# A change to a kernel

A Trainium2 kernel in raw Bass. Each change is traced through the code before it is run; then its result is given, and at the end why.

## The inputs

The reference program's inputs, by name, type and shape:

~~~text
x: float32 [3125, 128]
src: int32 [100000]
dst: int32 [100000]
edge_type_200: int32 [100000]
L0_gnn_rel_embed: float32 [200, 128]
L0_gnn_W_r1: float32 [128, 128]
L0_gnn_W_sl1: float32 [128, 128]
L0_gnn_W_el1: float32 [128, 128]
L0_gnn_W_r2: float32 [128, 128]
L0_gnn_W_sl2: float32 [128, 128]
L0_gnn_W_el2: float32 [128, 128]
L1_gnn_Wqk: float32 [128, 128]
L1_gnn_bqk: float32 [128]
L1_gnn_Wv: float32 [128, 128]
L1_gnn_bv: float32 [128]
L1_gnn_Wo: float32 [128, 128]
L1_gnn_bo: float32 [128]
L1_gnn_gamma: float32 [128]
L1_gnn_beta: float32 [128]
~~~

## The kernel

This version passes the check below. Parts that the changes do not touch are left out, as marked.

~~~python
from contextlib import ExitStack
import numpy as np
import concourse.bass as bass
from concourse import mybir
F32 = mybir.dt.float32
F16 = mybir.dt.float16
BF16 = mybir.dt.bfloat16
I32 = mybir.dt.int32
ALU = mybir.AluOpType
ACT = mybir.ActivationFunctionType
AX = mybir.AxisListType
N = 3125
E = 100000
D = 128
RELS = 200
NP = 125
NB = N // NP
TILES = E // NP
RH = 2
RL = RELS // RH
PL = NB + RH
EPS = 1e-5
SLOPE = (1.0 / 8.0 + 1.0 / 3.0) / 2.0
ROUND = 1.5 * 2.0**23
ROWS = 100
GT = 4
RT = TILES // ROWS
GROUPS = TILES // GT
PAD = 19
NS = N + PAD
LO = 126
LINES = ((0, 0), (15, -493), (32, -449), (50, -365))
BATCHES = (tuple((4, w) for w in (2, 3, 3, 3, 4, 4, 4, 5, 5, 5, 5, 6, 6, 6, 7, 7, 7, 7, 8, 8))
           + tuple((3, w) for w in (8, 9, 9, 9, 9, 10, 10, 10, 10, 11, 11, 11, 11, 11, 12, 12, 12, 12, 13, 13,
                                    14, 14, 14, 14, 14, 14, 15, 15, 15, 16, 16, 16, 16, 16, 16, 17, 17, 17, 17, 17)))
LONG = 20
WM = BATCHES[-1][1]
ONE_BANK = 95
SPANS = (18, 36)
def first_group(b):
    return sum(n for n, _ in BATCHES[:b])
def width(g):
    b = 0
    while first_group(b + 1) <= g:
        b += 1
    return BATCHES[b][1]
def start(g, t):
    a, b = LINES[t]
    return max(0, round((2 * a * g + b) / 1024)) if t else 0
def reach(g):
    w = width(g)
    assert all(start(g, t + 1) <= start(g, t) + w for t in range(GT - 1))
    return start(g, GT - 1) + w
assert all(reach(g) <= SPANS[g >= ONE_BANK] for g in range(GROUPS))
def view(base, at, rows, cols, dt):
    size = {F32: 4, I32: 4, F16: 2, BF16: 2}[dt]
    v = base[0:rows, at // 4:(at + cols * size) // 4]
    return v if dt == F32 else v.bitcast(dt)
def one_hot_bytes(b):
    n, w = BATCHES[b]
    return n * GT * (2 * LO + (NB * w + w % 2) + RH * w) * 2
HALF = tuple(max(one_hot_bytes(b) for b in range(len(BATCHES)) if b % 2 == 0 and (b < LONG) == early) for early in (True, False))
RING = max(b % 2 * HALF[b >= LONG] + one_hot_bytes(b) for b in range(len(BATCHES)))
def ring(work, b):
    n, w = BATCHES[b]
    tiles = n * GT
    at = b % 2 * HALF[b >= LONG]
    lo = view(work, at, NP, tiles * 2 * LO + 2, F16)
    at += tiles * 2 * LO * 2
    mw = NB * w + w % 2
    m = view(work, at, NP, tiles * mw, F16).rearrange("p (t c) -> p t c", t=tiles)
    at += tiles * mw * 2
    r = view(work, at, NP, tiles * RH * w, F16).rearrange("p (t c) -> p t c", t=tiles)
    return lo, m, r
def planes_of(g):
    return ((0, 0, PL),) if g < ONE_BANK else ((0, 0, 14), (1, 14, PL))
def within(nc, v, most):
    return nc.s_assert_within(v, 0, most, skip_runtime_bounds_check_because="the fields are clamped before they are packed")
LB = 2
CHUNKS = -(-NB // LB)
READY = (58, 82, 100, 115, 128, 140, 151, 162, 171, 180, 189, 197, 200)
FIRST_SLOT = 66
KEY_AT, X_AT, PART_AT, HEAD = 2112, 2500, 2760, 500
KEY_TILES = 48
MOVED = 44
KEY_GROUP, PART_GROUP, HEAD_CHUNK = 156, 165, 6
DIRECT = 10
def blocks_of(c):
    return min(LB, NB - c * LB)
def batch_of(g):
    b = 0
    while first_group(b + 1) <= g:
        b += 1
    return b
def plan():
    slots = [[] for _ in range(GROUPS + 1)]
    for c in range(CHUNKS):
        s0 = FIRST_SLOT if c == 0 else READY[c] + 3
        s1 = READY[c + 1] + 1 if c + 1 < CHUNKS else GROUPS
        s0, s1 = min(s0, GROUPS), min(s1, GROUPS)
        slots[s0].append(("own", c, 0))
        for j in range(NB):
            slots[s0 + 1 + (s1 - s0) * j // (NB + 1) if s0 < GROUPS else GROUPS].append(("sum", c, j))
        slots[s1].append(("self", c, 0))
        slots[s1].append(("rest", c, 0))
        slots[min(GROUPS, s1 + 2)].append(("agg", c, 0))
    at = {}
    for g, steps in enumerate(slots):
        for kind, c, j in steps:
            at[kind, c] = g
    assert all(at["agg", c] <= at["own", c + 1] for c in range(CHUNKS - 1))
    return slots, at
PARTS_B = NB * 3 * D * 2
HN_B = NB * D * 4
WORK = 41840 + 512
ORDER2 = tuple(range(2, CHUNKS - 1)) + (1, 0, CHUNKS - 1)
MOST_STEP = 25
def places_of_layers(work):
    found = {}
    at = 0
    def place(name, rows, cols, dt=F32, begin=None):
        nonlocal at
        at = at if begin is None else begin
        found[name] = view(work, at, rows, cols, dt)
        at += cols * {F32: 4, I32: 4, F16: 2, BF16: 2}[dt]
        at += -at % 4
        assert at <= WORK, name
    place("rel_parts", RL, RH * 3 * D, BF16, RING)
    place("wr", D, D)
    place("ws", D, 2 * D)
    place("ht", D, LB * NP)
    place("t1", NP, LB * D)
    place("t2", NP, LB * D)
    place("iota_h", NP, NB * WM + WM % 2, F16)
    place("carry", 128, 2 * 28, F16)
    place("places", 1, GROUPS, I32)
    place("ones_h", RL, 2, F16)
    place("degs", NP, NB)
    place("half", NP, 1)
    place("hn", 128, NB * D, F32, 0)
    place("parts", NP, NB * 3 * D, BF16)
    place("h_t2", D, LB * NP)
# ... lines 143 to 164 left out
def messages(nc, ctx, T, src, dst, rel, x, rel_embed, weights1, weights2, wqk_d, bqk_d, h_dram, h1_dram, heads, x2, h3):
    flat, counts, work, ident_h, small = T["counts_flat"], T["counts"], T["work"], T["ident_h"], T["small"]
    flat_b = flat[:, :].bitcast(BF16).rearrange("p (h d) -> p h d", d=NS)
    flat_f = flat[:, :].bitcast(F32).rearrange("p (h d) -> p h d", d=NS // 2)
    def sem(name):
        return ctx.enter_context(nc.semaphore(name))
    local = ExitStack()
    psum = local.enter_context(nc.psum_tensor("sums", [128, 8, 512], F32))
    key_ps = psum.rearrange("p (k b) c -> p k (b c)", b=2)
    P = places_of_layers(work)
# ... lines 175 to 179 left out
    def place(plane, at, rows, cols, dt):
        cells = cols * {F32: 2, I32: 2, F16: 1}[dt]
        v = flat[0:rows, plane * NS + at:plane * NS + at + cells]
        return v if dt == F16 else v.bitcast(dt)
    EDGES = E // ROWS
    dst_i, src_i, rel_i = (place(5 + a, 100, ROWS, EDGES, I32) for a in range(3))
# ... lines 186 to 194 left out
    def tiny(cols, dt=F32):
        nonlocal small_at
        small_at += 2 * cols
        return place(16, small_at - 2 * cols, ROWS, cols, dt)
    base, tb, nx, starts = (tiny(RT) for _ in range(4))
    group_i = tiny(RT, I32)
    gb, after, room, limit, least, w_c = (tiny(2) for _ in range(6))
# ... lines 202 to 211 left out
    def parts1(c):
        at = PART_AT if c < HEAD_CHUNK else 0
        return flat_b[0:NP, 0:NB, at:at + 3 * D].rearrange("p j (s f) -> p j s f", s=3)
    def key_plane(b):
        return b // 3 if b < LONG else 7 + (b - LONG) // 4
    def keys_of(b):
        t = BATCHES[b][0] * GT
        if b < MOVED:
            piece = counts[0:NP, key_plane(b), KEY_AT:KEY_AT + 8 * KEY_TILES].rearrange("p (a t k) -> p a t k", a=2, k=4)
            i = (b % 3 if b < LONG else (b - LONG) % 4) * t
            return piece[:, 0, i:i + t, :], piece[:, 1, i:i + t, :]
        piece = counts[0:NP, b - MOVED, 3 * D:3 * D + 8 * t].rearrange("p (a t k) -> p a t k", a=2, k=4)
        return piece[:, 0], piece[:, 1]
    KEY_PIECES = ((0, 1, 48, 0), (1, 5, 48, 48), (6, 1, 32, 288), (7, 10, 48, 320))
    def key_copy(k, piece):
        p0, n, t, t0 = KEY_PIECES[piece]
        out = counts[0:NP, p0:p0 + n, KEY_AT:KEY_AT + 8 * KEY_TILES].rearrange("p n (a t k) -> p n a t k", a=2, k=4)
        out = out[:, :, k % 2, 0:t, k // 2 * 2:k // 2 * 2 + 2]
        got = key_ps[0:NP, k, t0:t0 + n * t].rearrange("p (n t) -> p n t", n=n)[:, :, :, None].broadcast_to([NP, n, t, 2])
        return out, got
# ... lines 232 to 243 left out
    own_done, ht_out, self_done, self_taken, sums_done, agg_out, agg_done = (
        sem("m_" + n) for n in ("own_done", "ht_out", "self_done", "self_taken", "sums_done", "agg_out", "agg_done"))
    iso_set, norm_set, y_step, y_done, h1_out = (sem("m_" + n) for n in ("iso_set", "norm_set", "y_step", "y_done", "h1_out"))
    put_out, parts_moved, keys_moved, heads_in = (sem(n) for n in ("put_out", "parts_moved", "keys_moved", "heads_in"))
    hn_in = [sem(f"hn_in{i}") for i in range(4)]
    rounded2, parts2_ready = sem("rounded2"), sem("parts2_ready")
    slots, at_slot = plan()
    PIECES2 = ((0, 5), (5, 10), (10, 15), (15, 20), (20, 22), (22, 24), (24, 25))
    assert PIECES2[3][1] == DIRECT * LB
    piece_of = lambda j: next(i for i, (j0, j1) in enumerate(PIECES2) if j < j1)
    SCALED = 34
    ROUNDS = ((40, 45, 50, 55, 60), (48, 53, 58, 63, 68))
    RESTS = ((12, 13, 14, 16, 17), (14, 15, 16, 18, 19))
    R = {n: sem("r_" + n) for n in ("begin", "edges", "ramp", "prep", "hot", "used", "block_sum", "block_out", "again", "deg", "deg_step",
                                    "root", "hn_in", "rounded", "parts", "turned", "turned_out", "summed", "summed_out", "self", "el", "agg",
                                    "step", "chunk", "rounded2", "parts2")}
    r_at = HN_B
    def r_place(rows, cols, dt):
        nonlocal r_at
        v = view(work, r_at, rows, cols, dt)
        r_at += cols * 4
        assert r_at <= PARTS_B + HN_B
        return v
# ... lines 267 to 276 left out
    PLANES = ((0, NB, node, NP), (NB, PL, kind, RL))
    FULL = NB // LB
    r_chunks = lambda eng, f: (f(0, LB), eng_loop(eng, f), f(FULL, NB - FULL * LB))
    def eng_loop(eng, f):
        with eng.Fori(1, FULL) as c:
            f(c, LB)
    def again_sp(sp):
        sp.wait_ge(R["begin"], 1)
        with nc.allow_non_contiguous_dma("the second path loads the edges one by one"):
            for t, v in ((node_i, src), (dest_i, dst), (type_i, rel)):
                sp.dma_start(t, v.rearrange("(t p) -> p t", p=NP)).then_inc(R["edges"], 16)
        sp.dma_start(hn[0:NP, :], h_dram).then_inc(R["hn_in"], 16)
    def again_pool(pool):
        pool.wait_ge(R["begin"], 1)
        pool.iota(ramp_i, pattern=[[1, NP]], base=0, channel_multiplier=0).then_inc(R["ramp"], 1)
    def again_pe(pe):
# ... lines 293 to 308 left out
        def chunk(c, nb):
# ... lines 310 to 331 left out
            for b in range(nb):
                last = pe.matmul(r_agg[:, b, :], r_aggt[:, b * NP:(b + 1) * NP], wr, start=True, stop=True)
            last.then_inc(R["agg"], 1)
        r_chunks(pe, chunk)
        pe.wait_ge(R["parts2"], 10)
# ... lines 337 to 345 left out
        def chunk(c, nb):
            act.wait_ge(R["turned"], c + 1)
            act.copy(r_ht[:, 0:nb * NP], r_h[:, 0:nb * NP]).then_inc(R["turned_out"], 1)
            act.wait_ge(R["summed"], c + 1)
            act.copy(r_aggt[:, 0:nb * NP], r_g[:, 0:nb * NP]).then_inc(R["summed_out"], 1)
            act.wait_ge(R["self"], c + 1)
            for b in range(nb):
                act.mul(t1[:, b, :], r_self[:, b, 1, :], iso[:, bass.ds(c * LB + b, 1)]).then_inc(R["el"], 1)
# ... lines 354 to 360 left out
    def again_dve(dve):
# ... lines 362 to 392 left out
        def split(rounded, ready):
            for i in range(5):
                v = slice(5 * i, 5 * i + 5)
                dve.wait_ge(R[rounded], 2 * i + 1)
                dve.tensor_tensor(hn_n[:, v, :], hn_n[:, v, :], parts[:, v, 0, :], ALU.subtract).then_inc(R[ready], 1)
                dve.wait_ge(R[rounded], 2 * i + 2)
                dve.tensor_tensor(parts[:, v, 2, :], hn_n[:, v, :], parts[:, v, 1, :], ALU.subtract).then_inc(R[ready], 1)
        split("rounded", "parts")
        def chunk(c, nb):
            per = 2 * LB
            dve.wait_ge(R["el"], c * LB + nb)
            for b in range(nb):
                dve.scalar_tensor_tensor(t1[:, b, :], r_self[:, b, 0, :], some[:, bass.ds(c * LB + b, 1)], t1[:, b, :], ALU.mult, ALU.add).then_inc(R["step"], 1)
            dve.wait_ge(R["agg"], c + 1)
            dve.wait_ge(R["step"], c * per + nb)
            for b in range(nb):
                dve.scalar_tensor_tensor(t1[:, b, :], r_agg[:, b, :], norm[:, bass.ds(c * LB + b, 1)], t1[:, b, :], ALU.mult, ALU.add).then_inc(R["step"], 1)
            dve.wait_ge(R["step"], c * per + 2 * nb)
            t = t1[:, 0:nb, :]
            dve.scalar_tensor_tensor(hn_n[:, bass.ds(c * LB, nb), :], t, SLOPE, t, ALU.mult, ALU.max).then_inc(R["chunk"], 1)
# ... lines 413 to 421 left out
    L = {n: sem("l2_" + n) for n in ("wts", "ident", "turned", "turned_out", "summed", "summed_out", "self", "el", "agg", "step", "chunk", "x_in",
                                     "last_in", "x2_ready", "x2_out", "x2_last", "h3_ready", "h3_out", "h3_last", "var", "root", "h3_turned",
                                     "h3_t_out", "qk", "power")}
    LAST = CHUNKS - 1
    cells = lambda c: slice(c * LB * NP, c * LB * NP + blocks_of(c) * NP)
    x_of = lambda i: x_last if i == LAST else xc
    by_block = lambda v, c: v[cells(c), :].rearrange("(b p) f -> p b f", p=NP)
    with nc.Block() as block:
        @block.sync
        def _(sp):
# ... lines 432 to 446 left out
            def store(c):
                sp.wait_ge(y_done, c + 1)
                sp.dma_start(h1_dram[:, c * LB * D:(c + 1) * LB * D], t1.rearrange("p b f -> p (b f)")).then_inc(h1_out, 16)
            store(0)
# ... lines 451 to 463 left out
            for i in range(5):
                v = slice(5 * i, 5 * i + 5)
                sp.dma_start(counts[0:NP, v, 0:3 * D], counts[0:NP, v, PART_AT:PART_AT + 3 * D]).then_inc(parts_moved, 16)
            for c in range(3, DIRECT):
                store(c)
            sp.wait_ge(ring_free, len(BATCHES))
            sp.wait_ge(h1_out, 16 * DIRECT)
            for i, (j0, j1) in enumerate(PIECES2[:4]):
                sp.dma_start(hn[0:NP, j0 * D:j1 * D], h1_dram[:, j0 * D:j1 * D]).then_inc(hn_in[i], 16)
# ... lines 473 to 481 left out
            with sp.If_ne(flag, 0):
                sp.wait_ge(heads_in, 16 * 5)
                again_sp(sp)
                sp.wait_ge(R["parts2"], 10)
            sp.wait_ge(put, 2 * GROUPS)
            sp.wait_ge(agg_done, CHUNKS)
            for t, v in zip((wr, ws[:, 0:D], ws[:, D:]), weights2):
# ... lines 489 to 491 left out
            sp.dma_start(x_last, by_block(x, LAST)).then_inc(L["last_in"], 16)
            sp.wait_ge(y_done, CHUNKS)
            for i, c in enumerate(ORDER2[:-1]):
                if i:
# ... lines 496 to 511 left out
        def _(pool):
            steps = [0]
            def link(ins):
                steps[0] += 1
                ins.then_inc(pool_step, 1)
                pool.wait_ge(pool_step, steps[0])
            def by_group(tile, values):
                link(pool.memset(tile, values[-1][1]))
                for (_, v), (g, _) in reversed(list(zip(values, values[1:]))):
                    link(pool.affine_select(out=tile, in_=tile, compare_op=ALU.is_ge, fill=float(v), base=-g,
                                            pattern=[[1, 2]], channel_multiplier=2))
# ... lines 523 to 559 left out
            with pool.If_ne(flag, 0):
                again_pool(pool)
                pool.wait_ge(R["parts2"], 10)
            pool.wait_ge(put, 2 * GROUPS)
            pool.wait_ge(norm_set, CHUNKS)
            pool.memset(ident, 0.0).then_inc(L["ident"], 1)
# ... lines 566 to 575 left out
        def _(dve):
            steps = [0]
            def link(ins):
                steps[0] += 1
                ins.then_inc(prep, 1)
                dve.wait_ge(prep, steps[0])
# ... lines 582 to 585 left out
            dve.wait_ge(tables_done, 1)
            link(dve.tensor_tensor(gb, by_tile(base)[:, :, 0], limit, ALU.min))
            link(dve.tensor_tensor(by_tile(tb), by_tile(starts), over(gb), ALU.add))
            dve.wait_ge(next_in, 16)
            link(dve.tensor_copy(after[:, 0:1], gb[:, 1:2]))
            link(dve.tensor_copy(after[:, 1:2], nxt_i))
            link(dve.tensor_tensor(after, after, gb, ALU.subtract))
            link(dve.tensor_tensor(after, after, room, ALU.min))
            link(dve.tensor_scalar(after, after, 0.0, None, ALU.max))
            dve.scalar_tensor_tensor(words, after, 4096.0, gb, ALU.mult, ALU.add).then_inc(words_done, 1)
# ... lines 596 to 616 left out
                link(dve.tensor_scalar(bad[:, 1:2], dst_i[:, EDGES - 1:], nx[:, RT - 1:], None, ALU.is_gt))
                at = 2 + 2 * RT
                every = lambda v: v.rearrange("p (c e) -> p c e", e=MOST_STEP)[:, :, 0]
                link(dve.memset(bad[:, at:at + 1], 0.0))
                dve.wait_ge(dst_2_in, 16)
                link(dve.tensor_tensor(same, every(dst_i[0:ROWS - 2, :]), every(dst_2), ALU.is_equal))
                link(dve.tensor_reduce(bad[0:ROWS - 2, at:at + 1], same, AX.X, ALU.max))
                link(dve.tensor_tensor(nx, nx, tb, ALU.subtract))
                link(dve.tensor_tensor(by_tile(bad[:, 2:2 + RT]), by_tile(nx), over(w_c), ALU.is_ge))
                link(dve.tensor_tensor(bad[:, 2 + RT:2 + 2 * RT], base, tb, ALU.is_lt))
                link(dve.tensor_tensor(bad[:, at + 1:at + 3], by_tile(base)[:, :, 0], limit, ALU.is_gt))
                dve.wait_ge(outside_set, 3)
                link(dve.tensor_tensor(bad[:, at + 3:at + 5], by_tile(base)[:, :, 0], least, ALU.is_lt))
                link(dve.memset(bad[:, at + 5:], 0.0))
                link(dve.tensor_scalar(bad[0:1, at + 5:], base[0:1, 0:1], 0.0, None, ALU.is_gt))
                dve.tensor_reduce(T["outside"][0:ROWS, :], bad, AX.X, ALU.max).then_inc(outside_ready, 1)
            for k in (0, 2):
                dve.wait_ge(keys_turned, k + 1)
                dve.tensor_copy(*key_copy(k, 0)).then_inc(first_keys, 1)
            def statistics():
                dve.wait_ge(x_in, 16 * 5)
                for j in range(NB):
                    last = dve.bn_stats(stat[:, j, :], xs[:, j, :])
                link(last)
                dve.tensor_copy(mark, stat[0:1, 0, 0:1])
                for j in range(NB):
                    dve.bn_aggr(mv[:, j, :], stat[:, j, :]).then_inc(stats_done, 1)
            def relations():
                dve.wait_ge(rel_in, 16)
                for s in range(3):
                    dve.tensor_copy(rel_parts[:, :, s, :], rel_f).then_inc(rel_step, 1)
                    dve.wait_ge(rel_step, 2 * s + 1)
                    dve.tensor_tensor(rel_f, rel_f, rel_parts[:, :, s, :], ALU.subtract).then_inc(rel_step, 1)
                    dve.wait_ge(rel_step, 2 * s + 2)
            parts_t = parts1(0)
            def ending(c):
                nb = blocks_of(c)
                dve.wait_ge(agg_done, c + 1)
                dve.wait_ge(norm_set, c + 1)
                agg = psum[0:NP, 7, 0:LB * D].rearrange("p (b f) -> p b f", f=D)
                for b in range(nb):
                    k = c * LB + b
                    dve.scalar_tensor_tensor(t1[:, b, :], agg[:, b, :], norm[:, k:k + 1], t1[:, b, :], ALU.mult, ALU.add).then_inc(y_step, 1)
                done = LB * c + nb + c
                dve.wait_ge(y_step, done)
                t = t1[:, 0:nb, :]
                dve.tensor_tensor(t, t, t2[:, 0:nb, :], ALU.add).then_inc(y_step, 1)
                dve.wait_ge(y_step, done + 1)
                out = t if c < DIRECT else hn_n[:, c * LB:c * LB + nb, :]
                dve.scalar_tensor_tensor(out, t, SLOPE, t, ALU.mult, ALU.max).then_inc(y_done, 1)
            def position(g):
                b = batch_of(g)
                return 3 * (b + 1) + (g - first_group(b)) * 3 // BATCHES[b][0] + 1
            endings = {}
            for c in range(CHUNKS):
                if at_slot["agg", c] < GROUPS:
                    endings.setdefault(position(at_slot["agg", c]), []).append(c)
            for b, (n, w) in enumerate(BATCHES):
                if b == 0:
                    dve.wait_ge(first_keys, 4)
                if b == 3:
                    dve.wait_ge(later_keys, 12)
                if b == MOVED:
                    dve.wait_ge(keys_moved, 16 * 8)
                if b > 1:
                    dve.wait_ge(ring_free, b - 1)
                    dve.wait_ge(ring_ready, b - 1)
                lo, m, r = ring(work, b)
                t = n * GT
                key_lo, key_mr = keys_of(b)
                dve.tensor_tensor(lo[:, 0:t * 2 * LO].rearrange("p (t c two) -> p t c two", c=LO // 2, two=2),
                                  iota_h[:, None, 0:LO].rearrange("p o (c two) -> p o c two", two=2).broadcast_to([NP, 2 * t, LO // 2, 2]),
                                  key_lo.rearrange("p t (k two) -> p (t k) two", two=2)[:, :, None, :].broadcast_to([NP, 2 * t, LO // 2, 2]), ALU.is_equal)
                for c in endings.get(3 * b, ()):
                    ending(c)
                for k, out, c in ((0, m, NB * w + w % 2), (1, r, RH * w)):
                    last = dve.tensor_tensor(out.rearrange("p t (c two) -> p t c two", two=2),
                                             iota_h[:, None, 0:c].rearrange("p o (c two) -> p o c two", two=2).broadcast_to([NP, t, c // 2, 2]),
                                             key_mr[:, :, None, 2 * k:2 * k + 2].broadcast_to([NP, t, c // 2, 2]), ALU.is_equal)
                    if k == 0:
                        for q in endings.get(3 * b + 1, ()):
                            ending(q)
                last.then_inc(ring_ready, 1)
                for q in endings.get(3 * b + 2, ()):
                    ending(q)
                if b == 0:
                    checks()
                if b == 1:
                    statistics()
                if b == 3:
                    relations()
                if b == 6:
                    dve.wait_ge(root_x, 1)
                    dve.scalar_tensor_tensor(shift_x, mv[:, :, 0], -1.0, rstd, ALU.mult, ALU.mult).then_inc(scales_done, 1)
                    dve.wait_ge(outside_sum, 1)
                    dve.tensor_scalar(T["flag"][:, :], psum[0:1, 7, 0:1], 0.0, None, ALU.is_gt).then_inc(flagged, 1)
                for i in range(5):
                    v = slice(5 * i, 5 * i + 5)
                    if b == RESTS[0][i]:
                        dve.wait_ge(rounded1[0], i + 1)
                        dve.wait_ge(h_out[i], 16)
                        dve.tensor_tensor(xs[:, v, :], xs[:, v, :], parts_t[:, v, 0, :], ALU.subtract).then_inc(rest1[0], 1)
                    if b == RESTS[1][i]:
                        dve.wait_ge(rounded1[1], i + 1)
                        dve.tensor_tensor(parts_t[:, v, 2, :], xs[:, v, :], parts_t[:, v, 1, :], ALU.subtract).then_inc(rest1[1], 1)
            for p in sorted(endings):
                if p >= 3 * len(BATCHES):
                    for c in endings[p]:
                        ending(c)
            def split(i):
                v = slice(*PIECES2[i])
                dve.wait_ge(rounded2, 2 * i + 1)
                dve.tensor_tensor(hn_n[:, v, :], hn_n[:, v, :], parts[:, v, 0, :], ALU.subtract).then_inc(parts2_ready, 1)
                dve.wait_ge(rounded2, 2 * i + 2)
                dve.tensor_tensor(parts[:, v, 2, :], hn_n[:, v, :], parts[:, v, 1, :], ALU.subtract).then_inc(parts2_ready, 1)
            ending(DIRECT)
            for i in range(4):
                split(i)
            split(4)
            ending(DIRECT + 1)
            split(5)
            ending(DIRECT + 2)
            split(6)
            flag = dve.alloc_register("again_dve")
            dve.wait_ge(flagged, 1)
            dve.reg_load(flag, T["flag"][0:1, 0:1])
            with dve.If_ne(flag, 0):
                again_dve(dve)
            done = [0]
            def counted(ins):
                done[0] += 1
                ins.then_inc(L["step"], 1)
            def all_done():
                dve.wait_ge(L["step"], done[0])
            for i, c in enumerate(ORDER2):
                nb = blocks_of(c)
                first = c * LB
                xv = x_of(i)[:, 0:nb, :]
                t = tmp[:, 0:nb, :]
                dve.wait_ge(L["el"], sum(blocks_of(q) for q in ORDER2[:i + 1]))
                for b in range(nb):
                    counted(dve.scalar_tensor_tensor(tmp[:, b, :], self_v[:, b, 0, :], some[:, first + b:first + b + 1], tmp[:, b, :], ALU.mult, ALU.add))
                dve.wait_ge(L["agg"], i + 1)
                all_done()
                for b in range(nb):
                    counted(dve.scalar_tensor_tensor(tmp[:, b, :], agg_v[:, b, :], norm[:, first + b:first + b + 1], tmp[:, b, :], ALU.mult, ALU.add))
                all_done()
                counted(dve.scalar_tensor_tensor(t, t, SLOPE, t, ALU.mult, ALU.max))
                all_done()
                if i == LAST:
                    dve.wait_ge(L["last_in"], 16)
                else:
                    dve.wait_ge(L["x_in"], 16 * (i + 1))
                dve.tensor_tensor(t, t, xv, ALU.add).then_inc(L["x2_ready"], 1)
                dve.wait_ge(L["x2_ready"], i + 1)
# ... lines 772 to 788 left out
        def _(pe):
# ... lines 790 to 802 left out
            def layer1(kind, c, j):
# ... lines 804 to 807 left out
                if kind == "own":
                    pe.wait_ge(put, 2 * READY[c])
                    if c:
                        pe.wait_ge(agg_out, c)
                    else:
                        pe.wait_ge(outside_set, 3)
                        pe.wait_ge(flagged, 1)
# ... lines 815 to 825 left out
                    last.then_inc(own_done, 1)
                if kind == "sum":
                    if j == 0:
                        pe.wait_ge(ht_out, c + 1)
# ... lines 830 to 833 left out
                if kind == "self":
                    if c == 0:
                        pe.wait_ge(wts1, 16 * 3)
                    else:
                        pe.wait_ge(y_done, c)
                    for b in range(nb):
                        last = pe.matmul(ps2[0:NP, b * 2 * D:(b + 1) * 2 * D], ht[:, b * NP:(b + 1) * NP], ws, start=True, stop=True)
                    last.then_inc(self_done, 1)
                if kind == "rest":
# ... lines 843 to 847 left out
                    last.then_inc(sums_done, 1)
                if kind == "agg":
                    pe.wait_ge(agg_out, c + 1)
                    pe.wait_ge(self_taken, c + 1)
# ... lines 852 to 854 left out
            for b, (n, w) in enumerate(BATCHES):
                lo, m, r = ring(work, b)
                pe.wait_ge(ring_ready, b + 1)
                for q in range(n):
                    g = first_group(b) + q
                    if g < 3:
                        pe.wait_ge(later_keys, 3 * (g + 1))
                    else:
                        pe.wait_ge(put, 2 * (g - 2))
                    span = SPANS[g >= ONE_BANK]
                    wins = [(psum[:, 2 * (g % 3) + i, 0:(h1 - h0) * span].rearrange("p (h d) -> p h d", d=span), h0, h1) for i, h0, h1 in planes_of(g)]
                    for t in range(GT):
                        k = q * GT + t
                        cols = slice(start(g, t), start(g, t) + w)
                        for win, h0, h1 in wins:
                            c = min(h1, NB) - h0
                            pe.matmul(win[:, 0:c, cols], lo[:, k * 2 * LO:k * 2 * LO + 128],
                                      m[:, k, h0 * w:(h0 + c) * w].rearrange("p (h d) -> p h d", d=w), start=t == 0, stop=False, skip_group_check=True)
                        last = pe.matmul(win[:, c:, cols], lo[:, (2 * k + 1) * LO:(2 * k + 1) * LO + 128],
                                         r[:, k, :].rearrange("p (h d) -> p h d", d=w), start=False, stop=False, skip_group_check=True)
                    if q == n - 1:
                        last.then_inc(ring_free, 1)
                    for step in slots[g]:
                        layer1(*step)
                    pe.wait_ge(carry_ready, g + 1)
# ... lines 880 to 882 left out
                    if g == 12:
                        pe.wait_ge(later_keys, 12)
                        pe.wait_ge(outside_ready, 1)
                        pe.matmul(psum[0:1, 7, 0:1], T["outside"][:, :], one, start=True, stop=True).then_inc(outside_sum, 1)
                    if g == FIRST_SLOT:
                        flag = pe.alloc_register("again_pe")
                        pe.reg_load(flag, T["flag"][0:1, 0:1])
            for step in slots[GROUPS]:
                layer1(*step)
            with pe.If_ne(flag, 0):
                again_pe(pe)
            def own(i, c):
                for b in range(blocks_of(c)):
                    k = c * LB + b
                    if i == 0:
                        pe.wait_ge(parts2_ready, 2 * piece_of(k) + 2)
                    for s in range(3):
                        last = pe.matmul(ps_h[:, b * NP:(b + 1) * NP], parts[:, k, s, :], ident_h[0:NP, 0:NP], start=s == 0, stop=s == 2)
                last.then_inc(L["turned"], 1)
            def sums(i, c):
                w = blocks_of(c) * NP
                for j in range(NB):
                    if i == 0 and j in (j0 for j0, _ in PIECES2):
                        pe.wait_ge(parts2_ready, 2 * piece_of(j) + 2)
                    for s in range(3):
                        pe.matmul(ps_g[:, 0:w], parts[:, j, s, :], counts[0:NP, j, cells(c)], start=j == 0 and s == 0, stop=False)
                for h in range(RH):
                    for s in range(3):
                        last = pe.matmul(ps_g[:, 0:w], rel_parts[:, h, s, :], counts[0:RL, NB + h, cells(c)], start=False, stop=h == RH - 1 and s == 2)
                last.then_inc(L["summed"], 1)
            def h3_turn(i, c):
                pe.wait_ge(L["h3_ready"], i + 1)
                for b in range(blocks_of(c)):
                    last = pe.transpose(ps_x[:, b * NP:(b + 1) * NP], x_of(i)[:, b, :], ident[0:NP, 0:NP])
                last.then_inc(L["h3_turned"], 1)
            def weigh(i, c):
# ... lines 919 to 927 left out
                for b in range(blocks_of(c)):
                    last = pe.matmul(agg_v[:, b, :], agg_t2[:, b * NP:(b + 1) * NP], wr, start=True, stop=True)
                last.then_inc(L["agg"], 1)
            def qk(i, c):
                w = blocks_of(c) * NP
                pe.wait_ge(L["h3_t_out"], i + 1)
                pe.matmul(ps_q[:, 0:w], wqk, h3_t[:, 0:w], start=True, stop=True).then_inc(L["qk"], 1)
            pe.wait_ge(put, 2 * GROUPS)
            for i, c in enumerate(ORDER2):
                if c == 1:
# ... lines 938 to 950 left out
        def _(act):
# ... lines 952 to 961 left out
            def layer1(kind, c):
# ... lines 963 to 976 left out
                if kind == "self":
                    act.wait_ge(self_done, c + 1)
                    act.wait_ge(iso_set, 2 * c + 2)
                    if c:
                        act.wait_ge(y_done, c)
                        act.wait_ge(h1_out, 16 * min(c, DIRECT))
                    for b in range(nb):
                        k = c * LB + b
# ... lines 985 to 992 left out
            def round1(i, s):
                v = slice(5 * i, 5 * i + 5)
                if s == 0:
                    act.wait_ge(normed, 5 * (i + 1))
                else:
                    act.wait_ge(rest1[0], i + 1)
                act.copy(parts_t[:, v, s, :], xs[:, v, :]).then_inc(rounded1[s], 1)
            act.wait_ge(words_in, 16)
            CHUNK = 20
            for g in range(GROUPS):
                if g % CHUNK == 0:
                    regs = [act.alloc_register(f"place{g + k}") for k in range(CHUNK)]
# ... lines 1005 to 1016 left out
                act.wait_ge(summed, g + 1)
                if g + 1 < GROUPS:
                    slot = carry[:, (g + 1) % 2, :]
                    if g < ONE_BANK:
                        act.copy(slot[:, 0:PL, None], buf[:, 0, 0:PL * span].rearrange("p (h d) -> p h d", d=span)[:, :, bass.ds(step, 1)]).then_inc(carry_ready, 1)
                    else:
                        act.copy(slot.rearrange("p (b h) -> p b h", b=2)[:, :, :, None],
                                 buf[:, :, 0:14 * span].rearrange("p b (h d) -> p b h d", d=span)[:, :, :, bass.ds(step, 1)]).then_inc(carry_ready, 1)
# ... lines 1025 to 1027 left out
                for i, h0, h1 in planes_of(g):
                    act.copy(counts[:, h0:h1, bass.ds(at0, c)], buf[:, i, 0:(h1 - h0) * span].rearrange("p (h d) -> p h d", d=span)[:, :, 0:c]
                             ).then_inc(put, 2 if g < ONE_BANK else 1)
                if SCALED <= g < SCALED + NB:
                    j = g - SCALED
# ... lines 1033 to 1035 left out
                for s in range(2):
                    if g in ROUNDS[s]:
                        round1(ROUNDS[s].index(g), s)
                for kind, q, _ in slots[g]:
                    if kind in ("own", "self", "rest"):
                        layer1(kind, q)
            def split(i):
                v = slice(*PIECES2[i])
                if i < 4:
                    act.wait_ge(hn_in[i], 16)
                else:
                    act.wait_ge(y_done, DIRECT + i - 3)
                act.copy(parts[:, v, 0, :], hn_n[:, v, :]).then_inc(rounded2, 1)
                act.wait_ge(parts2_ready, 2 * i + 1)
                act.copy(parts[:, v, 1, :], hn_n[:, v, :]).then_inc(rounded2, 1)
            for kind, q, _ in slots[GROUPS]:
                if kind in ("own", "self", "rest"):
                    layer1(kind, q)
                    if kind == "own" and q == DIRECT + 1:
                        for i in range(5):
                            split(i)
                    if kind == "rest" and q == DIRECT + 2:
                        split(5)
            split(6)
# ... lines 1060 to 1064 left out
            def late(i, c):
                w = blocks_of(c) * NP
                act.wait_ge(L["h3_turned"], i + 1)
                act.copy(h3_t[:, 0:w], ps_x[:, 0:w]).then_inc(L["h3_t_out"], 1)
            def rows(i, c):
                w = blocks_of(c) * NP
                act.wait_ge(L["qk"], i + 1)
                act.activation(qk_t[:, cells(c)], ps_q[:, 0:w], ACT.Identity, bias=bqk)
# ... lines 1073 to 1093 left out
AB = 4
CLIP = 5.0
def attention(nc, ctx, T, wv, bv, wo, bo, gamma, beta, x2, out):
    counts, flat, work, small, ident = T["counts"], T["counts_flat"], T["work"], T["small"], T["ident"]
    def sem(name):
        return ctx.enter_context(nc.semaphore("a_" + name))
    at = 0
    spare_at = NB * NS
    def place(rows, cols):
        nonlocal at
        v = view(work, at, rows, cols, F32)
        at += cols * 4
        assert at <= WORK
        return v
    def spare(rows, cols):
        nonlocal spare_at
        v = flat[0:rows, spare_at:spare_at + 2 * cols].bitcast(F32)
        spare_at += 2 * cols
        assert spare_at <= PL * NS
        return v
    WIDE = AB * NP
# ... lines 1115 to 1117 left out
    PB = 4
# ... lines 1119 to 1135 left out
    def ps(name):
        return local.enter_context(nc.psum_tensor("a_" + name, [128, 512], F32))
# ... lines 1138 to 1146 left out
    FULL = NB // AB
    assert NB - FULL * AB == 1
    units = [(c, j, 1) for c in range(FULL) for j in range(NB)] + [(FULL, j, min(AB, NB - j)) for j in range(0, NB, AB)]
    first_unit = lambda c: c * NB
    end_unit = lambda c: (c + 1) * NB if c < FULL else len(units)
    blocks = lambda c: AB if c < FULL else 1
    halves = lambda c: ((0, 2), (1, 2)) if c < FULL else ((0, 1),)
    cols = lambda u: units[u][2] * NP if units[u][0] == FULL else WIDE
    AHEAD = 3
    N_AT, F_AT, BEGIN_AT, END_AT = 3, 4, 6, (7, 16)
    LAST_N, LAST_F, LAST_BEGIN = 0, 1, 2
    def bc(v):
        return v.rearrange("(o f) -> o f", o=1).broadcast_to([NP, D])
    def rows(v, c, h, n):
        at = c * WIDE + 2 * h * NP
        return v[at:at + n * NP, :].rearrange("(b p) f -> p b f", p=NP)
    with nc.Block() as block:
# ... lines 1164 to 1178 left out
        def _(pe):
            def score(u):
                c, j, n = units[u]
                out = ps_s[u % 4]
                if c < FULL:
                    last = pe.matmul(out[0:NP, :WIDE], qk_t[:, j * NP:(j + 1) * NP], qk_t[:, c * WIDE:(c + 1) * WIDE], start=True, stop=True)
                else:
                    for i in range(n):
                        last = pe.matmul(out[0:NP, i * NP:(i + 1) * NP], qk_t[:, (j + i) * NP:(j + i + 1) * NP], qk_t[:, FULL * WIDE:], start=True, stop=True)
                last.then_inc(scores, 1)
            def weighted(u):
                c, j, n = units[u]
                pe.wait_ge(p_ready, u + 1)
                if j == 0 and c > 1:
                    pe.wait_ge(hv_out, c - 1)
                for i in range(n):
                    last = pe.matmul(ps_o[c % 2][:, 0:cols(u) // n], h3[:, j + i, :], pbuf[u % PB][:, i * NP:i * NP + cols(u) // n],
                                     start=j + i == 0, stop=j + i == NB - 1)
                last.then_inc(pv_done, 1)
            def totals(c):
                pe.wait_ge(acc_done, end_unit(c))
                if c:
                    pe.wait_ge(inv_step, 2 * c - 1)
                if c < FULL:
                    for b in range(AB):
                        last = pe.matmul(ps_n[0:NP, b:b + 1], acc[c % 2][:, b * NP:(b + 1) * NP], ones, start=True, stop=True)
                else:
                    for b in range(AB):
                        last = pe.matmul(ps_n[0:NP, 0:1], acc[c % 2][:, b * NP:(b + 1) * NP], ones, start=b == 0, stop=b == AB - 1)
                last.then_inc(n_done, 1)
            def final(c):
                pe.wait_ge(hv_out, c + 1)
                if c:
                    for h, _ in halves(c - 1):
                        pe.wait_ge(y_ready[h], c)
                for b in range(blocks(c)):
                    last = pe.matmul(ps_f[0:NP, b * D:(b + 1) * D], hv[:, b * NP:(b + 1) * NP], wvo, start=True, stop=True)
                last.then_inc(f_done, 1)
# ... lines 1217 to 1251 left out
            def root(c, h, n):
                pool.wait_ge(var_done[h], c + 1)
                pool.tensor_tensor(rstd[h][:, 0:n], mv[h][:, 0:n, 1], power.broadcast_to([NP, n]), ALU.pow).then_inc(root_done[h], 1)
# ... lines 1255 to 1277 left out
            def below(u):
                act.wait_ge(scores, u + 1)
                s = ps_s[u % 4][0:NP, 0:cols(u)]
                act.activation(s, s, ACT.Relu, bias=five, scale=-float(D) ** -0.5).then_inc(limited, 1)
            def exponent(u):
                act.wait_ge(limited, u + 1)
                s = ps_s[u % 4][0:NP, 0:cols(u)]
                act.activation(s, s, ACT.Exp, bias=five, scale=-1.0).then_inc(exped, 1)
            def take(c):
                act.wait_ge(pv_done, end_unit(c))
                if c:
                    act.wait_ge(f_done, c)
                w = blocks(c) * NP
                act.copy(hv[:, 0:w], ps_o[c % 2][:, 0:w]).then_inc(hv_out, 1)
# ... lines 1292 to 1308 left out
        def _(dve):
            done = [0]
            def counted(ins):
                done[0] += 1
                ins.then_inc(step, 1)
            def all_done():
                dve.wait_ge(step, done[0])
# ... lines 1316 to 1328 left out
            def begin(c):
                nb = blocks(c)
                dve.wait_ge(n_done, c + 1)
                dve.tensor_scalar(inv[:, 0:nb], ps_n[0:NP, 0:nb], 1e-30, None, ALU.max).then_inc(inv_step, 1)
                dve.wait_ge(inv_step, 2 * c + 1)
                dve.reciprocal(inv[:, 0:nb], inv[:, 0:nb]).then_inc(inv_step, 1)
                dve.wait_ge(inv_step, 2 * c + 2)
                dve.wait_ge(f_done, c + 1)
            def ending(c, h, n, part):
                at = c * AB + 2 * h
                v = y[h][:, 0:n, :]
                if part == 0:
                    if c:
                        dve.wait_ge(y_out[h], 16 * c)
                    for b in range(n):
                        k = 2 * h + b
                        counted(dve.scalar_tensor_tensor(y[h][:, b, :], ps_f[0:NP, k * D:(k + 1) * D], inv[:, k:k + 1], h3[:, at + b, :], ALU.mult, ALU.add))
                if part == 1:
                    all_done()
                    for b in range(n):
                        counted(dve.scalar_tensor_tensor(y[h][:, b, :], bvo, some[:, at + b:at + b + 1], y[h][:, b, :], ALU.mult, ALU.add))
                if part == 2:
                    all_done()
                    counted(dve.tensor_tensor(v, v, bo_b[:, None, :].broadcast_to([NP, n, D]), ALU.add))
                if part == 3:
                    all_done()
                    for b in range(n):
                        counted(dve.bn_stats(bn[h][:, b, :], y[h][:, b, :]))
                if part == 4:
                    all_done()
                    dve.tensor_copy(mark, bn[h][0:1, 0, 0:1])
                    for b in range(n):
                        counted(dve.bn_aggr(mv[h][:, b, :], bn[h][:, b, :]))
                    all_done()
                    dve.tensor_scalar(mv[h][:, 0:n, 1], mv[h][:, 0:n, 1], EPS, None, ALU.add).then_inc(var_done[h], 1)
                if part == 5:
                    dve.wait_ge(root_done[h], c + 1)
                    for b in range(n):
                        counted(dve.tensor_scalar(y[h][:, b, :], y[h][:, b, :], mv[h][:, b, 0:1], rstd[h][:, b:b + 1], ALU.subtract, ALU.mult))
                if part == 6:
                    all_done()
                    counted(dve.tensor_tensor(v, v, gamma_b[:, None, :].broadcast_to([NP, n, D]), ALU.mult))
                if part == 7:
                    all_done()
                    counted(dve.tensor_tensor(v, v, beta_b[:, None, :].broadcast_to([NP, n, D]), ALU.add))
                if part == 8:
                    all_done()
                    dve.wait_ge(xr_in[h], 16 * (c + 1))
                    dve.tensor_tensor(v, v, xr[h][:, 0:n, :], ALU.add).then_inc(y_ready[h], 1)
# ... lines 1378 to 1410 left out
def program(nc, x, src, dst, rel, rel_embed, w_r1, w_sl1, w_el1, w_r2, w_sl2, w_el2, wqk, bqk, wv, bv, wo, bo, gamma, beta, out):
    h_dram = nc.dram_tensor("h_nodes", (NP, NB * D), F32).ap()
    h1_dram = nc.dram_tensor("h_layer_one", (NP, NB * D), F32).ap()
    heads = nc.dram_tensor("first_columns", (NP, NB * HEAD), F16).ap()
    x2 = nc.dram_tensor("x_after_messages", (N, D), F32).ap()
    h3 = nc.dram_tensor("h_attention", (NP, NB * D), F32).ap()
    with ExitStack() as ctx:
        def sb(name, shape, dt):
            return ctx.enter_context(nc.sbuf_tensor(name, shape, dt))
        flat = sb("counts", [128, PL * NS], F16)
        T = {"counts_flat": flat, "counts": flat[:, :].rearrange("p (h d) -> p h d", d=NS),
             "work": sb("work", [128, WORK // 4], F32),
# ... lines 1423 to 1427 left out
        T["h3_in"] = [ctx.enter_context(nc.semaphore(f"h3_in{i}")) for i in range(6)]
        messages(nc, ctx, T, src, dst, rel, x, rel_embed, (w_r1, w_sl1, w_el1), (w_r2, w_sl2, w_el2), wqk, bqk, h_dram, h1_dram, heads, x2, h3)
        attention(nc, ctx, T, wv, bv, wo, bo, gamma, beta, x2, out)
_INS = ["x", "src", "dst", "edge_type_200", "L0_gnn_rel_embed", "L0_gnn_W_r1", "L0_gnn_W_sl1", "L0_gnn_W_el1", "L0_gnn_W_r2", "L0_gnn_W_sl2",
        "L0_gnn_W_el2", "L1_gnn_Wqk", "L1_gnn_bqk", "L1_gnn_Wv", "L1_gnn_bv", "L1_gnn_Wo", "L1_gnn_bo", "L1_gnn_gamma", "L1_gnn_beta"]
def kernel(**inputs):
# ... lines 1434 to 1437 left out
    for name in _INS:
        a = np.ascontiguousarray(inputs[name])
        arrays[f"in_{name}"] = a
        args.append(nc.dram_tensor(f"in_{name}", a.shape, mybir.dt.from_np(a.dtype), kind="ExternalInput").ap())
    args.append(nc.dram_tensor("out_0", (N, D), F32, kind="ExternalOutput").ap())
# ... lines 1443 to 1446 left out
~~~

## The check

Each version is built for the chip and then run in the instruction-level simulator with its race detector on. The run must end, and the outputs must be finite and agree with the reference within bounds. A version can fail by a data race, a semaphore race, a deadlock, NaN or inf, wrong values, a read of memory that it has not written, or a refusal by the build. The simulator fills memory that was never written with NaN and refuses most reads of bytes that still belong to an earlier tile.

## Change 1, to the kernel above

~~~diff
--- before.py
+++ after.py
@@ -79,7 +79,8 @@
 LB = 2
 CHUNKS = -(-NB // LB)
 READY = (58, 82, 100, 115, 128, 140, 151, 162, 171, 180, 189, 197, 200)
-FIRST_SLOT = 66
+FIRST_SLOT = 72
+AT_ONCE = 8
 KEY_AT, X_AT, PART_AT, HEAD = 2112, 2500, 2760, 500
 KEY_TILES = 48
 MOVED = 44
@@ -100,7 +101,8 @@
         s0, s1 = min(s0, GROUPS), min(s1, GROUPS)
         slots[s0].append(("own", c, 0))
         for j in range(NB):
-            slots[s0 + 1 + (s1 - s0) * j // (NB + 1) if s0 < GROUPS else GROUPS].append(("sum", c, j))
+            slots[min(s0 + 1 + j // AT_ONCE, GROUPS)].append(("sum", c, j))
+        s1 = min(s0 + 1 + NB // AT_ONCE, GROUPS)
         slots[s1].append(("self", c, 0))
         slots[s1].append(("rest", c, 0))
         slots[min(GROUPS, s1 + 2)].append(("agg", c, 0))
@@ -653,6 +655,8 @@
                 nb = blocks_of(c)
                 dve.wait_ge(agg_done, c + 1)
                 dve.wait_ge(norm_set, c + 1)
+                if c:
+                    dve.wait_ge(y_done, c)
                 agg = psum[0:NP, 7, 0:LB * D].rearrange("p (b f) -> p b f", f=D)
                 for b in range(nb):
                     k = c * LB + b
@@ -729,7 +733,8 @@
                 dve.tensor_tensor(hn_n[:, v, :], hn_n[:, v, :], parts[:, v, 0, :], ALU.subtract).then_inc(parts2_ready, 1)
                 dve.wait_ge(rounded2, 2 * i + 2)
                 dve.tensor_tensor(parts[:, v, 2, :], hn_n[:, v, :], parts[:, v, 1, :], ALU.subtract).then_inc(parts2_ready, 1)
-            ending(DIRECT)
+            if at_slot["agg", DIRECT] == GROUPS:
+                ending(DIRECT)
             for i in range(4):
                 split(i)
             split(4)
~~~

### Trace

1. The diff, hunk by hunk.
 - `FIRST_SLOT` goes from 66 to 72, and `AT_ONCE = 8` is new. This moves chunk 0 and PE's `reg_load` of the flag.
 - `plan()`: sums go eight to a slot, and `s1` is recomputed. This moves "self", "rest" and "agg".
 - `ending(c)` gains `wait_ge(y_done, c)` for c > 0.
 - The fixed `ending(DIRECT)` is now conditional on `at_slot["agg", DIRECT] == GROUPS`.

2. The plan by hand, with GROUPS = 200 and NB = 25. Since `24 // 8 = 3`, sums fill s0+1..s0+4, `s1` = s0+4 and agg is s0+6.
 - c=0: own 72, sums 73..76, self/rest 76, agg 78.
 - c=1: 85, 89, 91. c=5: 143, 147, 149. c=6: 154, 158, 160.
 - c=9: 183, 187, 189. c=10: 192, 196, 198.
 - c=11 and c=12: all in slot 200, chunk 11 wholly before chunk 12.
 - The assert gives 78<=85, ..., 198<=200, 200<=200, and it holds. In slot 76 the sum j=24 is appended before self and rest.

3. Can PE start chunk 0's sums before DVE can finish the parts? Blocks 20..24 get their third part at `RESTS[1][4]` = batch 19. Their sums now sit at slots 75 and 76. Slot 75 belongs to batch 18 (groups 72..75), so PE may stall there before batch 19. DVE's batch 19 needs `ring_free` >= 18, raised at group 71, and `rounded1[1]` >= 5, raised by ACT at group 68. Neither needs PE past 75. ending(0) is at position(78) = 60+1+1 = 62, in batch 20, after that rest. No cycle. PE's exact wait on the parts is left out.

4. Chunk 1 round the engines. PE's self at slot 89 waits `y_done` >= 1. ending(0) needs `agg_done` 1 from slot 78, and batch 20 needs `ring_free` >= 19, raised at group 75. ACT's self waits `y_done` >= 1 and `h1_out` >= 16, from `store(0)`. PE's agg at 91 waits `agg_out` and `self_taken`, which ACT gives at slot 89. ACT's carry for group 90 precedes its layer work there, so PE reaches 91.

5. Could an SP wait before `store(3)` now come too late? Chunk 4's self is at 135 instead of 141 and needs `h1_out` >= 64. The printed part copies before that store show no wait on a later group; lines 451 to 463 are left out and cannot be judged.

6. Bank 7 holds agg, which ending reads. Self(c) writes there only after `y_done` >= c. `t1` is rewritten by ACT after `y_done` and `h1_out`. These gates use counts, not slot distance, so compressing slots leaves them intact. The own bank lies in the omitted part of layer1.

7. The added wait: ending(c-1) raised `y_done` to c earlier on the same queue, so it is always satisfiable. The `y_step` target 3c+nb is unchanged.

8. Is ending(10) run exactly once? Its agg slot is 198, so the guard skips the old call and the dictionary takes it. Batch 59 starts at group 197, so the position is 3*60 + 3//3 + 1 = 182. As 182 >= 180, the loop after all batches runs it. ending(9) has position 173, in batch 57, so order is kept.

9. ending(10) writes `hn_n` blocks 20 and 21, which are bytes 10240..11264 of `work`, inside the ring. Group 199 may still be reading batch 59. `HALF[True]` is the largest even late batch, w=17: 12*(252+426+34)*2 = 17088 bytes. Batch 59 therefore starts at 17088, clear of the write. Batch 58 covers these bytes, but its readers are groups 194..196, ahead of agg at slot 198. The Trainium skill says matmuls complete in program order, so `agg_done` >= 11 covers those reads. DVE's own batch 58 writes are ordered through `ring_ready`, PE and `agg_done`.

10. SP's `hn` loads cover blocks 0..19, ending at byte 10240, so they miss the early result. ACT's split(4) waits `y_done` >= 11. It follows split(0), whose `hn_in[0]` load followed `ring_free` 60, so parts at 28160 onward do not hit live ring bytes. The splits still hang on own of chunk 11 and rest of chunk 12, both in slot 200.

11. The relocated parts: chunk 5 ends its sums at 147, before `PART_GROUP` 165, and chunk 6 still begins at 154. PE's flag load at 72 follows own(0), which waits `flagged`.

12. No printed line yields a fault. The riskiest new access is ending(10) writing `hn_n` while group 199 may run. The 17088-byte half and `dve.wait_ge(agg_done, c + 1)` close it. The remaining doubt is an omitted SP or layer1 wait tied to the old spacing. The forecast is a pass.

Verdict before the run: it passes the check (chance of passing: 85 in 100).

### Result

The version passed the check. It also gave the right result on a Trainium2 chip.

## Why change 1 passed

A near version failed with a data race:

~~~text
RaceCondition: Single-core race (core 0)
WRITE(work) without proper synchronization with prior op READ(work) which is DVE instruction #331, but this WRITE is only synchronized with DVE instructions through #330.
Prior Instruction I-1076 : DVE TensorScalarPtr wait:S[m_y_step]>=33 out=[dt.float32@work_set+2560:[[10588, 125], [1, 256]]] in=[dt.float32@work_set+9562:[[10588, 125], [1, 256]], 0.22916666666666666, dt.float32@work_set+9562:[[10588, 125], [1, 256]]] op0=AluOpType.mult reverse0=False op1=AluOpType.max reverse1=False apply_transpose=False is_tensor_scalar_addr=False is_scalar_tensor_tensor=True is_tensor_tensor_scan=False negate_second_output=False  update:S[m_y_done]++1
[cut]
~~~

From that version to this one:

~~~diff
--- before.py
+++ after.py
@@ -734,5 +734,6 @@
                 dve.wait_ge(rounded2, 2 * i + 2)
                 dve.tensor_tensor(parts[:, v, 2, :], hn_n[:, v, :], parts[:, v, 1, :], ALU.subtract).then_inc(parts2_ready, 1)
-            ending(DIRECT)
+            if at_slot["agg", DIRECT] == GROUPS:
+                ending(DIRECT)
             for i in range(4):
                 split(i)
~~~

The easiest place to break was the call of `ending(10)`. The new plan puts its agg in slot 198, below GROUPS = 200. The dictionary therefore holds it at position 182, and the loop after the batches runs it. `if at_slot["agg", DIRECT] == GROUPS:` then skips the old fixed call.

The near version has the unconditional `ending(DIRECT)`. Its message names as prior the last operation of `ending(10)`: the `y_step` target is 32, plus 1 gives `S[m_y_step]>=33`, and word 2560 is byte 10240, block 20 of `hn_n`. That instruction reads `t1` and raises `y_done` to 11. The writer is cut; likely it is the first `scalar_tensor_tensor` of the second call, which writes `t1` again. Its waits `agg_done` >= 11 and `y_done` >= 10 are already met without that instruction, so nothing orders the write after the read.

The deciding rule comes from the message: the checker wants a wait between such a read and write even on one engine. The code shows the double call. Had it got past the race, it would also have added the norm term twice and raised `y_done` once too often (not run). In the passing version each chunk ends once, and `dve.wait_ge(y_done, c)` orders each ending after the previous one's read.

The trace in hindsight. The forecast was right. Step 8 decided it: agg slot 198, position 182, old call skipped by the guard. The counts in steps 2, 3, 8, 9 and 10 recount: slots 192, 196 and 198; position 62; 12*(252+426+34)*2 = 17088; bytes 10240 to 11264; parts of block 20 at 28160. Step 12 ranked the `hn_n` write first, while the near version failed through the second call, which step 8 had closed. Step 5 rested on left-out SP lines, step 3 on PE's unprinted wait for the parts, and step 6 on the left-out `ps2` placement and ACT's unprinted write of `t1`. The pass settles those doubts for this version.

To carry over. When a schedule change moves a step across the boundary between an in-loop table and a fixed call after the loop, compute its new slot and check that exactly one of the two sites emits it. A second emission may find all its count waits already met.
